# A change to a kernel

A Trainium2 kernel in raw Bass. Each change is traced through the code before it is run; then its result is given, and at the end why.

## The inputs

From the reference program:

~~~python
kernel_name = 'mk_gnn_preln_d2_gnn_r16_14cde9'
~~~

The reference program's inputs, by name, type and shape:

~~~text
x: float32 [3125, 256]
src: int32 [103125]
dst: int32 [103125]
edge_type_16: int32 [103125]
L0_gnn_W1: float32 [256, 256]
L0_gnn_b1: float32 [256]
L0_gnn_W2: float32 [256, 256]
L0_gnn_b2: float32 [256]
L0_gnn_W3: float32 [256, 256]
L0_gnn_b3: float32 [256]
L1_gnn_relvectors: float32 [16, 256]
L1_gnn_w_ih: float32 [768, 256]
L1_gnn_w_hh: float32 [768, 256]
L1_gnn_b_ih: float32 [768]
L1_gnn_b_hh: float32 [768]
~~~

## The kernel

This version passes the check below. Parts that the changes do not touch are left out, as marked.

~~~python
from contextlib import ExitStack
import concourse.bass as bass
from concourse import mybir
ALU = mybir.AluOpType
ACT = mybir.ActivationFunctionType
AX_X = mybir.AxisListType.X
F32, F16, I32 = mybir.dt.float32, mybir.dt.float16, mybir.dt.int32
RMAX = bass.bass_isa.ReduceOp.max
P = 128
EPS = 1e-5
BANK = 512
QUARTERS = 4
SUPER = QUARTERS * P
WINDOW = 20
# ... lines 15 to 26 left out
    def __init__(self, sem, by=1):
        self.sem, self.by, self.n = sem, by, 0
    def up(self):
        self.n += self.by
        return self.sem, self.by
# ... lines 32 to 34 left out
def program(nc, x, src, dst, rel, convs, relvec, w_ih_t, w_hh_t, b_ih, b_hh, x1_dram, table_dram, out):
    N, D = x.shape
    E = src.shape[0]
    R = relvec.shape[0]
    T = -(-N // P)
    TAIL = N - (T - 1) * P
    NS = -(-E // SUPER)
    Q = -(-NS // P)
# ... lines 43 to 46 left out
    CW = (N + WINDOW) // 2 * 2
    HALVES = D // P
# ... lines 49 to 59 left out
    SP, PE, DVE, ACTE, POOL = nc.sync, nc.tensor, nc.vector, nc.scalar, nc.gpsimd
    def rows(t):
        return P if t < T - 1 else TAIL
    with ExitStack() as ctx:
        def sb(name, shape, dt):
            return ctx.enter_context(nc.sbuf_tensor(name, shape, dt))
        def sem(name):
            return ctx.enter_context(nc.semaphore(name))
# ... lines 68 to 72 left out
        bias = [params[:, (2 * HALVES + i) * D:(2 * HALVES + i + 1) * D] for i in range(3)]
# ... lines 74 to 77 left out
        ident = sb("ident", [P, P], F32)
        ident16 = sb("ident16", [P, P], F16)
        ones16 = sb("ones16", [P, 1], F16)
        stats = sb("stats", [P, 2, 6], F32)
        moments = sb("moments", [P, T, 2], F32)
# ... lines 83 to 87 left out
        fours = sb("fours", [P, 8], F32)
        bounds = sb("bounds", [P, 8], F32)
        scales = sb("scales", [P, 8], F32)
        verdict = sb("verdict", [P, 1], F32)
        verdict_i = sb("verdict_i", [1, 1], I32)
        ps = ctx.enter_context(nc.psum_tensor("ps", [P, 8, BANK], F32))
        flat = count[:, :, :].rearrange("p t c -> p (t c)")
        at = [0]
# ... lines 96 to 113 left out
        asked = early(Q * QUARTERS).rearrange("p (q j) -> p q j", q=Q)
# ... lines 115 to 119 left out
        def aside(t, n, first=0):
            return count[:, t, ASIDE + first:ASIDE + first + n]
        ASIDES = 1 + 30 * (WINDOW - 1)
        EACH = QUARTERS * NS
        assert EACH % 2 == 0 and EACH // 2 <= BANK
        assert ASIDE > ASIDES and ASIDE + 2 * EACH <= CW and at[0] <= 6 * CW and WINDOW == 20 and T == 25
        rank_is = [aside(6 + w // 2, EACH, EACH * (w % 2)) for w in range(WINDOW)]
        low_of = [[aside(16 + 2 * q + i, WINDOW // 2 * P).rearrange("p (w k i) -> p w k i", k=P, i=2) for i in range(2)] for q in range(Q)]
        high_of = aside(20, WINDOW * Q * T).rearrange("p (w k i) -> p w k i", k=T, i=2)
        first_node = aside(21, 2 * Q, 4).bitcast(I32)
        steps_w, node_i, low_i, high_i = (
            aside(21, 2 * WINDOW * Q, 100 + 2 * WINDOW * Q * i).bitcast(I32).rearrange("p (q w) -> p q w", w=WINDOW)
            for i in range(4))
        low_h, high_h = (aside(22, WINDOW * Q, WINDOW * Q * i).rearrange("p (q w) -> p q w", w=WINDOW) for i in range(2))
        degree = aside(23, 8 * T).bitcast(F32).rearrange("p (i t) -> p i t", i=4)
# ... lines 135 to 141 stand in the diff
        h1 = node_a[:, :, :, :].rearrange("p t a d -> p (t a d)").bitcast(F32).rearrange("p (t d) -> p t d", t=T)
        flat_a, flat_b = (n[:, :, :, :].rearrange("p t a d -> p (t a d)") for n in (node_a, node_b))
        at_piece = [0]
        def piece(of, n, dt=F16):
# ... lines 146 to 150 left out
        rel_k, rank_k, span_k = (piece(flat_b, EACH) for _ in range(3))
        low_k, key_k = (piece(flat_b, EACH).rearrange("p (s j i) -> p s j i", j=QUARTERS, i=2) for _ in range(2))
# ... lines 153 to 178 left out
        AHEAD = len(x1_tile)
        H_BANK, RZ_BANK, N_BANK = 3, (4, 5), (6, 7)
# ... lines 181 to 184 left out
        XG = (T - 1) // 6
        assert (T - 1) % 6 == 0
        x_in = [sem(f"x_in{g}") for g in range(XG + 1)]
# ... lines 188 to 194 left out
        dve_seq, act_seq = Count(sem("dve_seq")), Count(sem("act_seq"))
# ... lines 196 to 201 left out
        def load_rows(engine, row, of, got):
            engine.dma_start(row[:, 0:Q - 1, :], of[0:whole * SUPER].rearrange("(q p e) -> p q e", p=P, e=SUPER)).then_inc(got, 16)
            engine.wait_ge(pads_set, PADS)
            for r0, r1 in ((0, rest // 16 * 16), (rest // 16 * 16, rest)):
                engine.dma_start(row[r0:r1, Q - 1, :], of[(whole + r0) * SUPER:(whole + r1) * SUPER].rearrange("(p e) -> p e", e=SUPER)).then_inc(got, 16)
            engine.dma_start(row[rest:rest + 1, Q - 1, 0:LEFT], of[FULL * SUPER:E].rearrange("(p e) -> p e", p=1)).then_inc(got, 16)
        def prepare_sp():
# ... lines 209 to 213 left out
            for g in range(XG):
                SP.dma_start(h1[:, g * 6:g * 6 + 6, :],
                             x[g * 6 * P:(g * 6 + 6) * P, :].rearrange("(t p) d -> p t d", p=P)).then_inc(x_in[g], 16)
            SP.dma_start(h1[0:TAIL, T - 1, :], x[(T - 1) * P:N, :]).then_inc(x_in[XG], 16)
        def load_params_sp():
            for i in range(2):
                SP.dma_start(weight[i], convs[i][0].rearrange("(f p) d -> p f d", p=P)).then_inc(w_in[i], 16)
            for i in range(3):
                SP.dma_start(bias[i], spread(convs[i][1])).then_inc(biases_in, 16)
        def prepare_pool():
            POOL.wait_ge(ident_zeroed, 1)
            POOL.affine_select(out=ident[:, :], in_=ident[:, :], compare_op=ALU.not_equal, fill=1.0,
                               base=0, pattern=[[-1, P]], channel_multiplier=1).then_inc(ident_made, 1)
            POOL.iota(iota_i[:, :], pattern=[[1, IOTA], [0, 2]], base=0, channel_multiplier=0).then_inc(iotas_made, 1)
            POOL.iota(steps_w, pattern=[[0, Q], [1, WINDOW]], base=0, channel_multiplier=0).then_inc(iotas_made, 1)
        def prepare_act():
# ... lines 230 to 233 left out
            ACTE.dma_start(next_row[:, 0:Q - 1],
                           dst[SUPER:(whole + 1) * SUPER].rearrange("(q p e) -> p q e", p=P, e=SUPER)[:, :, 0],
                           allow_slow_non_contiguous=True).then_inc(nexts_in, 16)
            ACTE.dma_start(next_row[0:rest, Q - 1:Q],
# ... lines 238 to 243 stand in the diff
            ACTE.wait_ge(types_in, 64)
            ACTE.activation(rel_r, rel_row, ACT.Copy).then_inc(rows_cast, 1)
            for bank, k in enumerate((low_k, rel_k, span_k, key_k, carry_k)):
                ACTE.wait_ge(rows_turned, bank + 1)
                turned = ps[:, bank, :].bitcast(F16).rearrange("p (j s) -> p j s", j=QUARTERS)[:, :, 0:NS]
                if k is carry_k:
                    ACTE.activation(k, turned[:, 0, :], ACT.Copy).then_inc(keys_out, 1)
                elif k is rel_k or k is span_k:
                    ACTE.activation(k.rearrange("p (s j) -> p j s", j=QUARTERS), turned, ACT.Copy).then_inc(keys_out, 1)
                else:
                    ACTE.activation(k.rearrange("p s j i -> p j s i"), turned.rearrange("p j (s i) -> p j s i", i=2),
                                    ACT.Copy).then_inc(keys_out, 1)
# ... lines 256 to 258 left out
        def prepare_dve():
            for pad, value in ((src_row[:, Q - 1, :], -1), (rel_row[:, Q - 1, :], -1), (next_row[:, :], N), (asked, 1.0), (not_asked, 0.0)):
                DVE.memset(pad, value).then_inc(pads_set, 1)
            DVE.memset(ident[:, :], 0.0).then_inc(ident_zeroed, 1)
            for j, (first, n) in enumerate(SPANS):
                DVE.memset(dst_row[:, Q - 1, j * P:(j + 1) * P], first).then_inc(pads_set, 1)
                DVE.memset(firsts_row[:, :, j:j + 1], float(first)).then_inc(pads_set, 1)
            for j, (first, n) in enumerate(SPANS):
                for r, limit in enumerate((first + n - 1, -first, -1 if j < QUARTERS - 1 else 0)):
# ... lines 268 to 276 left out
            DVE.memset(moments[:, :, :], 1.0).then_inc(*dve_seq.up())
# ... lines 278 to 287 left out
            DVE.tensor_copy(ident16[:, :], ident[:, :]).then_inc(ident16_made, 1)
            DVE.wait_ge(dst_in, 80)
            DVE.wait_ge(pads_set, PADS)
            DVE.tensor_tensor(origin, dst_row[:, :, 0:1].to_broadcast([P, Q, QUARTERS]), firsts_row,
                              ALU.add).then_inc(*dve_seq.up())
# ... lines 293 to 297 left out
            for j in range(0, QUARTERS, 2):
                both = slice(j * P, (j + 2) * P)
                DVE.scalar_tensor_tensor(out=key_r[:, :, both], in0=high_row[:, :, both], scalar=float(SPANS[j][1]),
                                         in1=span_r[:, :, both], op0=ALU.mult, op1=ALU.add).then_inc(rank_and_key, 1)
            DVE.wait_ge(nexts_in, 32)
            last = slice(SUPER - P, SUPER)
# ... lines 304 to 306 left out
            DVE.scalar_tensor_tensor(out=carry_r, in0=high_row[:, :, last], scalar=1.0, in1=shared_r,
                                     op0=ALU.add, op1=ALU.mult).then_inc(rank_and_key, 1)
# ... lines 309 to 315 left out
            DVE.tensor_reduce(broken_all[0:1, 0:1], chain[0:1, 0:NS - 1], AX_X, ALU.max).then_inc(*dve_seq.up())
# ... lines 317 to 325 left out
            DVE.tensor_reduce(row_max, parts, AX_X, ALU.max).then_inc(*dve_seq.up())
            DVE.tensor_reduce(row_min, parts, AX_X, ALU.min).then_inc(*dve_seq.up())
# ... lines 328 to 337 left out
            DVE.scalar_tensor_tensor(out=broken_rows, in0=broken_rows, scalar=0.0, in1=asked.unsqueeze(1).to_broadcast([P, 3, Q, QUARTERS]),
                                     op0=ALU.is_gt, op1=ALU.mult).then_inc(*dve_seq.up())
            DVE.wait_ge(*dve_seq.now)
            DVE.tensor_reduce(verdict[:, :], rules, AX_X, ALU.add).then_inc(verdict_summed, 1)
            DVE.wait_ge(judged, 1)
            DVE.tensor_copy(verdict_i[:, :], ps[0:1, 5, 0:1]).then_inc(verdict_in, 1)
        def prepare_pe():
            PE.wait_ge(ident16_made, 1)
            for bank, (row, ready, n) in enumerate(((low_r, rows_cast, 1), (rel_r, rows_cast, 2), (span_r, rank_and_key, 1),
# ... lines 347 to 349 left out
                for j in range(row.shape[2] // P):
                    for q in range(Q):
                        last = PE.transpose(quarter_bank[:, j, q * P:(q + 1) * P], row[:, q, j * P:(j + 1) * P], ident16[:, :])
                last.then_inc(rows_turned, 1)
            PE.wait_ge(verdict_summed, 1)
            PE.matmul(ps[0:1, 5, 0:1], verdict[:, :], ones[:, 0:1], start=True, stop=True).then_inc(judged, 1)
# ... lines 356 to 360 left out
        def inverse_root_act(src_ap, tmp):
            ACTE.wait_ge(root_due.sem, root_done.n + 1)
            ACTE.activation(tmp[0], src_ap, ACT.Sqrt).then_inc(*root_done.up())
# ... lines 364 to 375 left out
        x_stats, x_summed = sem("x_stats"), sem("x_summed")
# ... lines 377 to 426 left out
        def gru_h_act(order, i):
# ... lines 428 to 432 left out
            ACTE.activation(h_tile[slot][0:m, :], x1_tile[slot][0:m, :], ACT.Relu, bias=negmr[0:m, t:t + 1],
                            scale=rstd[0:m, t:t + 1]).then_inc(h_made, 1)
        def gru_turn_act(order, i):
# ... lines 436 to 439 left out
            ACTE.activation(h_t[i % 2][:, :, 0:m],
                            ps[:, H_BANK, 0:HALVES * P].rearrange("p (f n) -> p f n", f=HALVES)[:, :, 0:m],
                            ACT.Copy).then_inc(h_out, 1)
# ... lines 443 to 454 left out
        def gru_turn_pe(order, i):
# ... lines 456 to 459 left out
            for f in range(HALVES):
                turned = PE.transpose(ps[:, H_BANK, f * P:f * P + m], h_tile[i % AHEAD][0:m, f * P:(f + 1) * P], ident[0:m, 0:m])
            turned.then_inc(h_turned, 1)
        def gru_tile_pe(order, i, sums):
# ... lines 464 to 472 left out
            for n, (l, w, f) in enumerate([(sums[f], w_ih_sb, f) for f in range(HALVES)] +
                                          [(hs[f], w_hh_sb, f) for f in range(HALVES)]):
                done = PE.matmul(ps[0:m, rz, 0:2 * D], l, w[:, f, 0:2 * D], start=(n == 0), stop=(n == 2 * HALVES - 1))
            done.then_inc(rz_done, 1)
            for col, ls, w in ((0, sums, w_ih_sb), (D, hs, w_hh_sb)):
                for f in range(HALVES):
                    done = PE.matmul(ps[0:m, nn, col:col + D], ls[f], w[:, f, 2 * D:G], start=(f == 0), stop=(f == HALVES - 1))
# ... lines 480 to 482 left out
        def gru_tile_dve(order, i):
# ... lines 484 to 486 left out
            if i == 0:
                DVE.wait_ge(gru_b_in, 64)
                DVE.tensor_tensor(bias_rz, bias_rz, bias_rz2, ALU.add).then_inc(*dve_seq.up())
# ... lines 490 to 493 left out
            DVE.tensor_tensor(rz_gate[0:m, :], ps[0:m, rz, :], bias_rz[0:m, :], ALU.add).then_inc(biased, 1)
            DVE.wait_ge(n_done, i + 1)
            DVE.tensor_tensor(v, ps[0:m, nn, D:2 * D], bias_hn[0:m, :], ALU.add).then_inc(*dve_seq.up())
            DVE.wait_ge(*dve_seq.now)
            DVE.wait_ge(gates, i + 1)
            DVE.tensor_tensor(v, v, rz_gate[0:m, 0:D], ALU.mult).then_inc(*dve_seq.up())
            DVE.wait_ge(*dve_seq.now)
            DVE.tensor_tensor(v, ps[0:m, nn, 0:D], v, ALU.add).then_inc(n_sum, 1)
            DVE.wait_ge(n_sum, i + 1)
            DVE.tensor_tensor(v, v, bias_in[0:m, :], ALU.add).then_inc(n_due, 1)
# ... lines 504 to 506 left out
            DVE.tensor_tensor(h, h, rz_gate[0:m, D:2 * D], ALU.mult).then_inc(z_used, 1)
            DVE.tensor_tensor(v, v, x1_tile[slot][0:m, :], ALU.add).then_inc(*dve_seq.up())
            DVE.wait_ge(z_used, i + 1)
            DVE.wait_ge(*dve_seq.now)
            DVE.tensor_tensor(h, h, v, ALU.add).then_inc(result, 1)
        for engine in (SP, PE, DVE, ACTE, POOL):
            engine.wait_ge(verdict_in, 1)
        verdict_reg = nc.values_load(verdict_i[0:1, 0:1], min_val=0, max_val=3 * Q * QUARTERS * P + 3 + SETTLES)
        (hot_made, win_done, win_written, ranks_ready, counts_done, hist_due, degrees_done, factors_ready,
         table_high, table_ready, tile_looped, chunk_looped) = (sem(n) for n in (
# ... lines 517 to 523 stand in the diff
        early_in = [sem(f"early_in{g}") for g in range(len(RELOADS))]
        abs_made, abs_summed, small_maxed, small_reduced, scales_ready = (sem(n) for n in (
            "abs_made", "abs_summed", "small_maxed", "small_reduced", "scales_ready"))
        sums_done, sums_out, conv_done, conv_read, node_scaled, node_high, node_ready = (sem(n) for n in (
# ... lines 528 to 532 left out
        x_again = [sem(f"x_again{k}") for k in range(XS)]
        x1_out = [sem(f"x1_out{k}") for k in range(XS)]
        chunks = [0, NC - 1, *range(1, NC - 1)]
        tiles_of = {c: list(range(c * CHUNK // P, min((c + 1) * CHUNK // P, T))) for c in range(NC)}
# ... lines 537 to 548 stand in the diff
        HIGH_AT = LOW_AT + 2 * Q
        WEIGHT_AT = 28
        SCALE_AT = 33
        DEGREE_AT = 36
# ... lines 553 to 558 left out
        assert SCALE_AT + SCALE_STEPS <= FACTORS_AT < BEATS * ASIDES // (WINDOW - 1)
# ... lines 560 to 562 left out
        assert products_after[-1] == len(early_products)
        assert all(settled(u) < s for s, n in enumerate(products_after) for u, _, _ in early_products[:n])
        summed_at = [next(s for s in range(NS) if products_after[s] >= (u + 1) * 2 * T) for u in range(EARLY)]
        def out_slot(u):
# ... lines 567 to 574 stand in the diff
        shaped = [agg[:, 0, k * D:(k + 1) * D] for k in range(2)]
        staged = [agg[:, 1, k * D:(k + 1) * D].bitcast(F16).rearrange("p (a d) -> p a d", a=2) for k in range(2)]
        flat_dram = table_dram.rearrange("n d -> (n d)").bitcast(F16)
        def early_dram(first, end):
            size = P * 2 * D
            return flat_dram[first * size:end * size].rearrange("(t p d) -> p t d", p=P, d=2 * D)
        def window(s):
            return ps[:, s % RING, 0:KEYS].rearrange("p (t w) -> p t w", w=WINDOW)
# ... lines 583 to 587 left out
        def lanes(q):
            return min(P, NS - q * P)
        def build_pe():
# ... lines 591 to 594 left out
            for s in range(NS):
# ... lines 596 to 599 left out
                for j, (first, n) in enumerate(SPANS):
# ... lines 601 to 605 left out
                    def relations():
                        PE.matmul(ps[:, s % RING, last_tile + first:last_tile + first + n], rel_window(g, s % SMALL, j),
# ... lines 608 to 611 left out
                    else:
                        relations()
                        if s + 1 < NS:
                            PE.matmul(ps[:, (s + 1) % RING, last_tile:last_tile + 1], rel_window(g, s % SMALL, j),
# ... lines 616 to 622 left out
                if s == WEIGHT_AT // BEATS + 1:
                    PE.wait_ge(hist_due, 2)
                    for w in range(WINDOW):
                        for q in range(Q):
                            part, pair = divmod(w, WINDOW // 2)
                            last = PE.matmul(HIST, low_of[q][part][0:lanes(q), pair // 2, :, pair % 2],
                                             high_of[0:lanes(q), (q * WINDOW + w) // 2, :, w % 2],
                                             start=(w == 0 and q == 0), stop=(w == WINDOW - 1 and q == Q - 1), skip_group_check=True)
                    last.then_inc(degrees_done, 1)
                for u, t, part in early_products[issued:products_after[s]]:
                    early_product_pe(u, t, part)
                issued = products_after[s]
# ... lines 635 to 661 stand in the diff
                m = rows(t)
                if t == 0:
# ... lines 664 to 670 stand in the diff
                    last = PE.matmul(weighed(t)[0:m, :], turned_x(t)[:, f, 0:m], w_early[0][:, f, :], start=(f == 0), stop=(f == HALVES - 1))
# ... lines 672 to 678 stand in the diff
                                         skip_group_check=True)
                last.then_inc(abs_summed, 1)
        def early_product_pe(u, t, part):
            k, m = rows(t), rows(u)
# ... lines 683 to 689 left out
            last = PE.matmul(out_slot(u)[0:m, :], count[0:k, t, u * P:u * P + m], node_a[0:k, t, part, :],
                             start=(t == 0 and part == 0), stop=(t == T - 1 and part == 1), skip_group_check=True)
            if t == T - 1 and part == 1:
                last.then_inc(conv_done, 1)
# ... lines 694 to 697 left out
        def loops(op, first=0, end=T, engine=DVE):
            step = CW + P
            full = min(end, T - 1)
            diagonal = flat[:, first * step:first * step + (full - first) * step].rearrange("p (t c) -> p t c", c=step)[:, :, 0:P]
            done = engine.tensor_tensor(diagonal, diagonal, ident16[:, :].unsqueeze(1).to_broadcast([P, full - first, P]), op)
            if end == T:
                done.then_inc(*dve_seq.up())
                tail = count[0:TAIL, T - 1, (T - 1) * P:N]
                done = DVE.tensor_tensor(tail, tail, ident16[0:TAIL, 0:TAIL], op)
            return done
        def build_dve():
# ... lines 709 to 711 left out
            DVE.tensor_scalar(padding, rel_sj[:, NS - 1, :], 0.0, 64.0, ALU.is_lt, ALU.mult).then_inc(*dve_seq.up())
# ... lines 713 to 715 left out
            for m in range(PAIRS):
# ... lines 717 to 724 left out
                elif s0 + BATCH < NS:
# ... lines 726 to 732 left out
                if m == 0:
                    DVE.tensor_tensor(rank_sj, span_sj, firsts.unsqueeze(1).to_broadcast([P, NS, QUARTERS]), ALU.add).then_inc(*dve_seq.up())
                    DVE.wait_ge(*dve_seq.now)
                    DVE.tensor_tensor(rank_sj[:, NS - 1, :], rank_sj[:, NS - 1, :], padding, ALU.add).then_inc(*dve_seq.up())
# ... lines 737 to 743 left out
                            out_low_dve(u)
            DVE.wait_ge(win_written, NS)
            loops(ALU.add, EARLY).then_inc(chunk_looped, 1)
        def beside_dve(beat):
# ... lines 748 to 754 stand in the diff
                x_stats_dve(beat)
            if beat and beat % SUMS_AT == 0 and beat <= XG * 6:
                x_sums_dve(beat - SUMS_AT, beat)
            if beat == VARIANCE_AT:
# ... lines 759 to 764 left out
            if beat == NODES_AT:
                DVE.wait_ge(iotas_made, 2)
                for q in range(Q):
                    DVE.tensor_tensor(node_i[:, q, :], steps_w[:, q, :], first_node[:, q:q + 1].to_broadcast([P, WINDOW]),
                                      ALU.add).then_inc(*dve_seq.up())
# ... lines 770 to 782 left out
            if beat == WEIGHT_AT:
                DVE.wait_ge(*dve_seq.now)
                DVE.wait_ge(counts_done, 1)
                for q in range(Q):
                    some = high_of[0:lanes(q), q * WINDOW // 2:(q + 1) * WINDOW // 2, :, :]
                    cnt = CNT[0:lanes(q), q * WINDOW:(q + 1) * WINDOW].rearrange("p (w i) -> p w i", i=2)
                    DVE.tensor_tensor(some, some, cnt.unsqueeze(2).to_broadcast([lanes(q), WINDOW // 2, T, 2]), ALU.mult).then_inc(hist_due, 1)
# ... lines 790 to 795 stand in the diff
                inverse_root_dve(degree[:, 3, :], dinv[:, :], [degree[:, i, :] for i in range(3)], 2)
                DVE.wait_ge(scales_ready, 1)
                DVE.tensor_scalar(dscale[:, :], dinv[:, :], scales[:, 0:1], 0.5, ALU.mult, ALU.mult).then_inc(*dve_seq.up())
                DVE.wait_ge(*dve_seq.now)
                DVE.tensor_tensor(newt[:, 0, :], rstd[:, :], dscale[:, :], ALU.mult).then_inc(factors_ready, 1)
                DVE.tensor_scalar(newt[:, 1, :], dinv[:, :], scales[:, 3:4], None, ALU.mult).then_inc(*dve_seq.up())
                DVE.wait_ge(factors_ready, 1)
                DVE.tensor_scalar(dscale[:, :], dinv[:, :], scales[:, 0:1], None, ALU.mult).then_inc(*dve_seq.up())
                DVE.wait_ge(*dve_seq.now)
            t = beat - LOW_PART_AT
            if 0 <= t < T:
                m = rows(t)
                DVE.wait_ge(table_high, t + 1)
                DVE.scalar_tensor_tensor(out=node_a[0:m, t, 1, :], in0=weighed(t)[0:m, :], scalar=newt[0:m, 0, t:t + 1], in1=node_a[0:m, t, 0, :],
                                         op0=ALU.mult, op1=ALU.subtract).then_inc(table_ready, 1)
        def small_max_dve():
# ... lines 812 to 841 stand in the diff
            else:
                DVE.wait_ge(*dve_seq.now)
                DVE.tensor_scalar(scales[:, 3:6].bitcast(I32), bounds[:, 4:7].bitcast(I32), float(-14 * one), None,
                                  ALU.add).then_inc(scales_ready, 1)
        def out_table(u):
            return staged[u % 2] if u < EARLY else node_b[:, u, :, :]
        def out_bias_dve(u):
# ... lines 849 to 853 left out
            DVE.scalar_tensor_tensor(out=work[k][0:m, :], in0=out_slot(u)[0:m, :], scalar=newt[0:m, 1, u:u + 1], in1=xt[1][0:m, :],
                                     op0=ALU.mult, op1=ALU.add).then_inc(conv_read, 1)
        def out_shape_act(u):
# ... lines 857 to 860 left out
            ACTE.activation(shaped[k][0:m, :], work[k][0:m, :], ACT.Relu, scale=dscale[0:m, u:u + 1]).then_inc(node_scaled, 1)
# ... lines 862 to 864 left out
            ACTE.activation(out_table(u)[0:m, 0, :], shaped[k][0:m, :], ACT.Copy).then_inc(node_high, 1)
# ... lines 866 to 869 left out
        def build_act():
# ... lines 871 to 873 left out
            for s in range(NS):
# ... lines 875 to 880 left out
                ACTE.activation(to, window(s), ACT.Copy).then_inc(win_written, 1)
# ... lines 882 to 886 left out
        def beside_act(beat):
            if beat == 6:
                ACTE.wait_ge(small_in, 48)
                ACTE.activation(small_abs, small_early, ACT.Abs).then_inc(abs_made, 1)
            if beat in (4, 5):
                i = beat - 4
# ... lines 893 to 912 stand in the diff
                inverse_root_act(degree[:, 3, :], [degree[:, i, :] for i in range(3)])
            t = beat - WEIGH_AT
            if 0 <= t < T:
                m = rows(t)
                ACTE.wait_ge(x_weighted, t + 1)
                if t == 0:
                    ACTE.wait_ge(factors_ready, 1)
                ACTE.activation(node_a[0:m, t, 0, :], weighed(t)[0:m, :], ACT.Copy, scale=newt[0:m, 0, t:t + 1]).then_inc(table_high, 1)
        def build_sp():
# ... lines 922 to 934 left out
            for g, (first, end) in enumerate(RELOADS):
# ... lines 936 to 938 left out
            for i in (1, 2):
                SP.dma_start(bias[i], spread(convs[i][1])).then_inc(biases_in, 16)
        H_LAYER = HALVES * NC
        def sums_pe(h, nodes, c, f, tail_rows, ready_at, between):
# ... lines 943 to 948 left out
            for n, t in enumerate([*sources, T - 1]):
# ... lines 950 to 952 left out
                for part in range(2):
                    last = PE.matmul(ps[:, b, 0:cols], nodes[0:k, t, part, f * P:(f + 1) * P],
                                     count[0:k, t, c * CHUNK:c * CHUNK + cols],
                                     start=(n == 0 and part == 0), stop=(n == T - 1 and part == 1))
                if n == T - 1:
                    last.then_inc(sums_done, 1)
                between(n)
        def conv_pe(j, i, t, at_col, sums):
            m, b = rows(t), 4 + j % 4
            PE.wait_ge(conv_read, j - 3)
            for f in range(HALVES):
                done = PE.matmul(ps[0:m, b, 0:D], sums[:, f, at_col:at_col + m], weight[i % 2][:, f, :], start=(f == 0),
# ... lines 965 to 970 left out
        def layers_pe():
            PE.wait_ge(win_written, NS)
            PE.wait_ge(chunk_looped, 1)
            for u in range(EARLY, T):
                m = rows(u)
                PE.wait_ge(conv_read, u - OUT_SLOTS + 1)
                for t in range(T):
                    k = rows(t)
                    for part in range(2):
                        last = PE.matmul(out_slot(u)[0:m, :], count[0:k, t, u * P:u * P + m], node_a[0:k, t, part, :],
                                         start=(t == 0 and part == 0), stop=(t == T - 1 and part == 1))
                last.then_inc(conv_done, 1)
# ... lines 983 to 1019 left out
        def node_factor_dve(i):
            DVE.tensor_scalar(dscale[:, :], dinv[:, :], scales[:, i:i + 1], None, ALU.mult).then_inc(*dve_seq.up())
# ... lines 1022 to 1068 left out
        def norm_dve(i, c):
            tiles = tiles_of[c]
            cols = slice(tiles[0], tiles[-1] + 1)
            for t in tiles:
# ... lines 1073 to 1079 left out
                DVE.scalar_tensor_tensor(out=work[k][0:m, :], in0=ps[0:m, 4 + j % 4, 0:D], scalar=dinv[0:m, t:t + 1],
                                         in1=bias[2][0:m, :], op0=ALU.mult, op1=ALU.add).then_inc(conv_read, 1)
                DVE.wait_ge(conv_read, j + 1)
                DVE.wait_ge(x_again[slot], 16 * (n // XS + 1))
                DVE.tensor_tensor(x1, x1, work[k][0:m, :], ALU.add).then_inc(x1_added, 1)
# ... lines 1085 to 1087 left out
                DVE.bn_aggr(moments[0:m, t, :], stats[0:m, k, :]).then_inc(*dve_seq.up())
                DVE.wait_ge(*dve_seq.now)
            DVE.tensor_scalar(newt[:, 3, cols], moments[:, cols, 1], EPS, None, ALU.add).then_inc(*root_due.up())
            inverse_root_dve(newt[:, 3, cols], rstd[:, cols], [newt[:, q, cols] for q in range(3)], root_due.n)
            DVE.scalar_tensor_tensor(out=negmr[:, cols], in0=moments[:, cols, 0], scalar=-1.0, in1=rstd[:, cols],
                                     op0=ALU.mult, op1=ALU.mult).then_inc(*dve_seq.up())
            DVE.wait_ge(*dve_seq.now)
            DVE.tensor_scalar(newt[:, 0, cols], rstd[:, cols], scales[:, 2:3], None, ALU.mult).then_inc(*dve_seq.up())
            DVE.tensor_scalar(newt[:, 1, cols], negmr[:, cols], scales[:, 2:3], None, ALU.mult).then_inc(norm_ready, 1)
# ... lines 1097 to 1100 left out
        def node_high_act(j, t, nodes_next):
            m, k = rows(t), t % 2
            ACTE.wait_ge(node_scaled, j + 1)
            ACTE.activation(nodes_next[0:m, t, 0, :], scaled[k][0:m, :], ACT.Copy).then_inc(node_high, 1)
        def sums_act(h, to, cols, inverse_scale):
            ACTE.wait_ge(sums_done, h + 1)
            ACTE.activation(to[:, 0:cols], ps[:, h % AGG_RING, 0:cols], ACT.Copy, scale=inverse_scale).then_inc(sums_out, 1)
        def layers_act():
# ... lines 1109 to 1122 left out
            ACTE.activation(node_b[relation, T - 1, 0, :], xt[0][relation, :], ACT.Copy, scale=scales[relation, 2:3]).then_inc(rel_high, 1)
# ... lines 1124 to 1138 left out
            for i, c in enumerate(chunks):
                for f in range(HALVES):
# ... lines 1141 to 1144 left out
                    sums_act(h0 + HALVES * i + f, gru_sums[i % 2][f], min(CHUNK, N - c * CHUNK), scales[:, 5:6])
# ... lines 1146 to 1150 left out
        def norm_act(c):
            tiles = tiles_of[c]
            cols = slice(tiles[0], tiles[-1] + 1)
            inverse_root_act(newt[:, 3, cols], [newt[:, q, cols] for q in range(3)])
            ACTE.wait_ge(norm_ready, chunks.index(c) + 1)
            for t in tiles:
# ... lines 1157 to 1159 left out
                ACTE.activation(scaled[k][0:m, :], x_tile[n % XS][0:m, :], ACT.Relu, bias=newt[0:m, 1, t:t + 1],
                                scale=newt[0:m, 0, t:t + 1]).then_inc(x1_shaped, 1)
                ACTE.wait_ge(x1_shaped, n + 1)
                ACTE.activation(node_b[0:m, t, 0, :], scaled[k][0:m, :], ACT.Copy).then_inc(node_high, 1)
        def layers_sp():
# ... lines 1165 to 1185 left out
            for k in range(XS):
                SP.wait_ge(x1_out[k], 16 * len(range(k, T, XS)))
            gru_begin_sp(order)
            for n in range(T):
# ... lines 1190 to 1195 stand in the diff
            for u in range(EARLY):
                POOL.wait_ge(win_written, settled(u))
                loops(ALU.add, u, u + 1, POOL).then_inc(tile_looped, 1)
        counts_of_both = (dve_seq, act_seq, root_due, root_done)
# ... lines 1200 to 1212 left out
        at[0] = 0
        node_iota = early(N)
        hot = early(N)
        sums = early(HALVES * N).rearrange("p (f n) -> p f n", f=HALVES)
# ... lines 1217 to 1231 left out
        def settle(engine):
            engine.wait_ge(*pe_seq.now)
            engine.wait_ge(*dve_seq.now)
            engine.wait_ge(*act_seq.now)
# ... lines 1236 to 1247 left out
        def block_pool(k, layer, table, relations):
            if table is not None:
                POOL.wait_ge(source_here, 16)
                POOL.sem_inc(source_here, -16)
                POOL.indirect_dma_start(out=message[0:k, :], out_offset=None, in_=table,
                                        in_offset=bass.IndirectOffsetOnAxis(ap=source_id[0:k, 0:1], axis=0)).then_inc(message_here[layer].sem, 16)
            if relations:
                POOL.wait_ge(relation_here, 16)
                POOL.sem_inc(relation_here, -16)
                POOL.indirect_dma_start(out=relation_row[0:k, :], out_offset=None, in_=relvec,
                                        in_offset=bass.IndirectOffsetOnAxis(ap=relation_id[0:k, 0:1], axis=0)).then_inc(row_here.sem, 16)
        def block_pe(k, nth, f, layer, table, relations):
            PE.wait_ge(hot_here, 1)
            PE.sem_inc(hot_here, -1)
            if table is None:
                for t in range(T):
                    m = rows(t)
                    last = PE.matmul(ps[0:m, 0, t:t + 1], hot[0:k, t * P:t * P + m], ones_g[0:k, 0:1], start=False,
                                     stop=False, skip_group_check=True)
            else:
                PE.wait_ge(message_here[layer].sem, nth * 16 + (message_here[layer].n + 16))
                for c, start, cols in banks:
                    last = PE.matmul(ps[:, c, 0:cols], message[0:k, f * P:(f + 1) * P], hot[0:k, start:start + cols],
                                     start=False, stop=False, skip_group_check=True)
            if relations:
                PE.wait_ge(row_here.sem, nth * 16 + (row_here.n + 16))
                for c, start, cols in banks:
                    last = PE.matmul(ps[:, c, 0:cols], relation_row[0:k, f * P:(f + 1) * P], hot[0:k, start:start + cols],
                                     start=False, stop=False, skip_group_check=True)
            last.then_inc(block_done, 1)
# ... lines 1278 to 1292 left out
        def sum_all(layer, nodes, with_loops, relations):
# ... lines 1294 to 1297 left out
            POOL.wait_ge(*table_out.now)
            for f in range(HALVES):
# ... lines 1300 to 1305 left out
                if with_loops:
                    for t in range(T):
                        m, c = rows(t), t * P // BANK
                        PE.matmul(ps[:, c, t * P - c * BANK:t * P - c * BANK + m], nodes[0:m, t, f * P:(f + 1) * P],
                                  ident[0:m, 0:m], start=False, stop=False, skip_group_check=True).then_inc(*pe_seq.up())
# ... lines 1311 to 1315 left out
        def product_pe(t, w):
            settle(PE)
            for f in range(HALVES):
                last = PE.matmul(ps[0:rows(t), 7, 0:D], sums[:, f, t * P:t * P + rows(t)], w[:, f, :], start=(f == 0),
# ... lines 1320 to 1456 left out
~~~

## The check

Each version is built for the chip and then run in the instruction-level simulator with its race detector on. The run must end, and the outputs must be finite and agree with the reference within bounds. A version can fail by a data race, a semaphore race, a deadlock, NaN or inf, wrong values, a read of memory that it has not written, or a refusal by the build. The simulator fills memory that was never written with NaN and refuses most reads of bytes that still belong to an earlier tile. The race detector takes semaphore waits and drains, with what follows from them, as order. Queue order serves between TensorE's matmuls and transposes, except in the row-tile case below; on another engine it does not order a compute instruction's write after an earlier compute instruction's read, whatever the distance. It also counts as data races, when nothing orders them, two engines on one PSUM bank and 32-partition quadrant, reads included; two matmuls from different row tiles of one tiling mode into one bank and quadrant; and two Pool instructions in which different Q7 cores both read or both write the same 16 partitions, the cores being counted from each operand's start partition. A wait on an engine's compute instruction covers its earlier compute instructions. Most reads of SBUF or PSUM bytes last written under another tensor's name are refused, padding included.

## Change 1, to the kernel above

~~~diff
--- before.py
+++ after.py
@@ -135,7 +135,8 @@
         w_early = [aside(i, 2 * HALVES * D).bitcast(F32).rearrange("p (f d) -> p f d", f=HALVES) for i in range(2)]
         small_early, small_abs = (aside(i, 2 * (2 * HALVES + R * D // P)).bitcast(F32) for i in (2, 3))
         bias_early, rel_early = small_early[:, 0:2 * HALVES].rearrange("p (i f) -> p i f", i=2), small_early[:, 2 * HALVES:]
-        picks, counts_t = aside(4, 2 * WINDOW - 1), aside(5, EACH)
+        COUNT_ROWS = 32 + WINDOW
+        picks, counts_t = aside(4, 2 * COUNT_ROWS - 1), aside(5, EACH // 2).rearrange("p (s j) -> p s j", j=2)
         padding = aside(21, QUARTERS)
         firsts = aside(24, QUARTERS)
         x_raw = aside(24, 2 * T * 6, 8).bitcast(F32).rearrange("p (t k) -> p t k", k=6)
@@ -238,6 +239,7 @@
                            dst[whole * SUPER + 1:FULL * SUPER + 1].rearrange("(p e) -> p e", e=SUPER)[:, SUPER - 1:SUPER],
                            allow_slow_non_contiguous=True).then_inc(nexts_in, 16)
             ACTE.dma_start(asked[rest:rest + 1, Q - 1, LAST_FULL:QUARTERS], not_asked[0:1, LAST_FULL:QUARTERS]).then_inc(asked_in, 16)
+            ACTE.activation(scales[:, 7:8], asked[:, 0, 0:1], ACT.Sqrt).then_inc(*act_seq.up())
             load_rows(ACTE, rel_row, rel, types_in)
             ACTE.wait_ge(low_split, 1)
             ACTE.activation(low_r, low_row, ACT.Copy).then_inc(rows_cast, 1)
@@ -517,7 +519,8 @@
              "hot_made", "win_done", "win_written", "ranks_ready", "counts_done", "hist_due", "degrees_done",
              "factors_ready", "table_high", "table_ready", "tile_looped", "chunk_looped"))
         w_early_in, bias1_in, small_in = [sem(f"w_early_in{i}") for i in range(2)], sem("bias1_in"), sem("small_in")
-        x_centred, x_turned, x_turned_out, x_weighted = (sem(n) for n in ("x_centred", "x_turned", "x_turned_out", "x_weighted"))
+        x_turned, x_turned_out, x_weighted = (sem(n) for n in ("x_turned", "x_turned_out", "x_weighted"))
+        x_centred = [sem(f"x_centred{i}") for i in range(2)]
         ranks_counted, counts_out, columns_read = sem("ranks_counted"), sem("counts_out"), sem("columns_read")
         early_stored = [sem(f"early_stored{k}") for k in range(2)]
         RELOADS = [(first, min(first + 6, EARLY)) for first in range(0, EARLY, 6)]
@@ -537,12 +540,14 @@
         order = [t for c in chunks for t in tiles_of[c]]
         place = {t: i for i, t in enumerate(order)}
         done_before = [sum(len(tiles_of[c]) for c in chunks[:i]) for i in range(NC + 1)]
-        SCALE_STEPS = 7
+        SCALE_STEPS = 6
         SUMS_AT = 6
         CENTRE_AT = 6
         TURN_AT = 8
         COUNTS_AT = 24
-        COLUMNS_AT = 25
+        COLUMNS_AT = 7
+        COLUMNS_OUT_AT = 16
+        LATER_TURNS = 8
         VARIANCE_AT = T + 1
         NODES_AT = WINDOW
         LOW_AT = NODES_AT + 1
@@ -567,8 +572,11 @@
             return ps[:, RING + u % OUT_SLOTS, 0:D]
         def turned_x(t):
             return h1[:, t, :].rearrange("p (f n) -> p f n", f=HALVES)
-        counts_bank = (5, 7)
-        CNT, HIST, TURNED = ps[:, 5, 0:WINDOW * Q], ps[:, 5, WINDOW * Q:WINDOW * Q + T], ps[:, 6, 0:D].rearrange("p (f n) -> p f n", f=HALVES)
+        RANKS = ps[0:COUNT_ROWS, 5, 0:EACH // 2].rearrange("p (s j) -> p s j", j=2)
+        CNT, HIST = ps[:, 5, 0:WINDOW * Q], ps[:, 5, WINDOW * Q:WINDOW * Q + T]
+        def turned(t):
+            bank = 6 if t <= LATER_TURNS else 6 + t % 2
+            return ps[:, bank, 0:D].rearrange("p (f n) -> p f n", f=HALVES)
         COLUMNS = ps[:, 7, :].rearrange("p (i d) -> p i d", i=2)
         def weighed(t):
             return ps[:, 5 + t % 3, 0:D]
@@ -635,27 +643,31 @@
         def beside_pe(beat):
             if beat < WINDOW:
                 PE.wait_ge(ranks_ready, beat + 2)
-                for h, bank in enumerate(counts_bank):
-                    last = PE.matmul(ps[0:WINDOW, bank, 0:EACH // 2], picks[:, WINDOW - 1 - beat:2 * WINDOW - 1 - beat],
-                                     rank_is[beat][:, h * EACH // 2:(h + 1) * EACH // 2], start=(beat == 0), stop=(beat == WINDOW - 1))
+                ranks = rank_is[beat].rearrange("p (s j) -> p s j", j=QUARTERS)
+                for h in range(2):
+                    row = 32 * h + beat
+                    last = PE.matmul(RANKS, picks[:, COUNT_ROWS - 1 - row:2 * COUNT_ROWS - 1 - row], ranks[:, :, 2 * h:2 * h + 2],
+                                     start=(beat == 0 and h == 0), stop=(beat == WINDOW - 1 and h == 1))
                 if beat == WINDOW - 1:
                     last.then_inc(ranks_counted, 1)
             if beat == COUNTS_AT:
-                PE.wait_ge(counts_out, 2)
+                PE.wait_ge(counts_out, 1)
                 for q in range(Q):
                     for j in range(QUARTERS):
-                        last = PE.matmul(CNT[0:lanes(q), q * WINDOW:(q + 1) * WINDOW],
-                                         counts_t[0:WINDOW, :].rearrange("p (s j) -> p s j", j=QUARTERS)[:, q * P:q * P + lanes(q), j],
-                                         ident16[0:WINDOW, 0:WINDOW], start=(j == 0), stop=(j == QUARTERS - 1))
+                        some = slice(j // 2 * 32, j // 2 * 32 + WINDOW)
+                        last = PE.matmul(CNT[0:lanes(q), q * WINDOW:(q + 1) * WINDOW], counts_t[some, q * P:q * P + lanes(q), j % 2],
+                                         ident16[some, some], start=(j == 0), stop=(j == QUARTERS - 1))
                 last.then_inc(counts_done, 1)
             t = beat - TURN_AT
             if 0 <= t < T:
                 m = rows(t)
-                PE.wait_ge(x_centred, t + 1)
+                PE.wait_ge(x_centred[t % 2], t // 2 + 1)
+                if t == LATER_TURNS + 1:
+                    PE.wait_ge(columns_read, 1)
                 if t:
-                    PE.wait_ge(x_turned_out, t)
+                    PE.wait_ge(x_turned_out, t if t <= LATER_TURNS else t - 1)
                 for f in range(HALVES):
-                    last = PE.transpose(TURNED[:, f, 0:m], h1[0:m, t, f * P:(f + 1) * P], ident[0:m, 0:m])
+                    last = PE.transpose(turned(t)[:, f, 0:m], h1[0:m, t, f * P:(f + 1) * P], ident[0:m, 0:m])
                 last.then_inc(x_turned, 1)
             t = beat - WEIGH_AT
             if 0 <= t < T:
@@ -664,7 +676,6 @@
                     PE.wait_ge(w_early_in[0], 16)
                     PE.wait_ge(x_turned_out, T)
                     PE.wait_ge(root_due.sem, 2)
-                    PE.wait_ge(columns_read, 1)
                 elif t >= 3:
                     PE.wait_ge(table_ready, t - 2)
                 for f in range(HALVES):
@@ -672,7 +683,6 @@
                 last.then_inc(x_weighted, 1)
             if beat == COLUMNS_AT:
                 PE.wait_ge(abs_made, 2)
-                PE.wait_ge(counts_out, 2)
                 for i in range(2):
                     for f in range(HALVES):
                         last = PE.matmul(COLUMNS[:, i, :], xt[0][:, 0:P], agg[:, i, f * D:(f + 1) * D], start=(f == 0), stop=(f == HALVES - 1),
@@ -748,7 +758,7 @@
             if beat == 0:
                 DVE.memset(picks, 0.0).then_inc(*dve_seq.up())
                 DVE.wait_ge(*dve_seq.now)
-                DVE.memset(picks[:, WINDOW - 1:WINDOW], 1.0).then_inc(ranks_ready, 1)
+                DVE.memset(picks[:, COUNT_ROWS - 1:COUNT_ROWS], 1.0).then_inc(ranks_ready, 1)
             if beat < WINDOW:
                 DVE.tensor_scalar(rank_is[beat], rank_k, float(beat), None, ALU.is_equal).then_inc(ranks_ready, 1)
             if beat < T:
@@ -790,6 +800,8 @@
             if beat == DEGREE_AT:
                 DVE.wait_ge(degrees_done, 1)
                 DVE.tensor_scalar(degree[:, 3, :], HIST, 1.0, None, ALU.add).then_inc(*root_due.up())
+            if beat == COLUMNS_OUT_AT:
+                columns_max_dve()
             if SCALE_AT <= beat < SCALE_AT + SCALE_STEPS:
                 scale_dve(beat - SCALE_AT)
             if beat == FACTORS_AT:
@@ -812,30 +824,30 @@
             DVE.wait_ge(abs_made, 3)
             DVE.tensor_reduce(bounds[:, 4:6], small_abs[:, 0:2 * HALVES].rearrange("p (i f) -> p i f", i=2), AX_X, ALU.max).then_inc(small_maxed, 1)
             DVE.tensor_reduce(bounds[:, 6:7], small_abs[:, 2 * HALVES:], AX_X, ALU.max).then_inc(small_maxed, 1)
+        def columns_max_dve():
+            DVE.wait_ge(abs_summed, 1)
+            DVE.tensor_reduce(fours[:, 0:2], COLUMNS, AX_X, ALU.max).then_inc(columns_read, 1)
         def scale_dve(step):
             TOP = 16.0
             one = 1 << 23
             if step == 0:
-                DVE.wait_ge(abs_summed, 1)
-                DVE.tensor_reduce(fours[:, 0:2], COLUMNS, AX_X, ALU.max).then_inc(columns_read, 1)
-            elif step == 1:
                 DVE.wait_ge(small_reduced, 1)
                 DVE.wait_ge(columns_read, 1)
                 DVE.scalar_tensor_tensor(out=bounds[:, 0:1], in0=fours[:, 0:1], scalar=TOP, in1=fours[:, 2:3],
                                          op0=ALU.mult, op1=ALU.add).then_inc(*dve_seq.up())
                 DVE.tensor_scalar(bounds[:, 2:3], fours[:, 4:5], TOP, None, ALU.max).then_inc(*dve_seq.up())
-            elif step == 2:
+            elif step == 1:
                 DVE.wait_ge(*dve_seq.now)
                 DVE.scalar_tensor_tensor(out=bounds[:, 1:2], in0=fours[:, 1:2], scalar=bounds[:, 0:1], in1=fours[:, 3:4],
                                          op0=ALU.mult, op1=ALU.add).then_inc(*dve_seq.up())
-            elif step == 3:
+            elif step == 2:
                 DVE.wait_ge(*dve_seq.now)
                 DVE.tensor_scalar(bounds[:, 0:2], bounds[:, 0:2], 1.0, None, ALU.max).then_inc(*dve_seq.up())
-            elif step == 4:
+            elif step == 3:
                 DVE.wait_ge(*dve_seq.now)
                 DVE.tensor_scalar(bounds[:, 4:7].bitcast(I32), bounds[:, 0:3].bitcast(I32), 0x7F800000, None,
                                   ALU.bitwise_and).then_inc(*dve_seq.up())
-            elif step == 5:
+            elif step == 4:
                 DVE.wait_ge(*dve_seq.now)
                 DVE.tensor_scalar(scales[:, 0:3].bitcast(I32), bounds[:, 4:7].bitcast(I32), -1.0, float((2 * 127 + 14) * one),
                                   ALU.mult, ALU.add).then_inc(*dve_seq.up())
@@ -893,20 +905,18 @@
                 ACTE.wait_ge(w_early_in[i], 16)
                 ACTE.activation(agg[:, i, :].rearrange("p (f d) -> p f d", f=HALVES), w_early[i], ACT.Abs).then_inc(abs_made, 1)
             t = beat - CENTRE_AT
-            if 0 <= t < T:
+            if 0 <= t < T and t % 2 == 0:
                 m = rows(t)
                 ACTE.wait_ge(x_summed, min(t // 6, XG) + 1)
-                ACTE.activation(h1[0:m, t, :], h1[0:m, t, :], ACT.Identity, bias=moments[0:m, t, 0:1], scale=2.0).then_inc(x_centred, 1)
+                ACTE.activation(h1[0:m, t, :], h1[0:m, t, :], ACT.Identity, bias=moments[0:m, t, 0:1], scale=2.0).then_inc(x_centred[0], 1)
             t = beat - TURN_AT
             if 0 <= t < T:
                 m = rows(t)
                 ACTE.wait_ge(x_turned, t + 1)
-                ACTE.activation(turned_x(t)[:, :, 0:m], TURNED[:, :, 0:m], ACT.Relu).then_inc(x_turned_out, 1)
+                ACTE.activation(turned_x(t)[:, :, 0:m], turned(t)[:, :, 0:m], ACT.Relu).then_inc(x_turned_out, 1)
             if beat == WINDOW - 2:
                 ACTE.wait_ge(ranks_counted, 1)
-                for h, bank in enumerate(counts_bank):
-                    ACTE.activation(counts_t[0:WINDOW, h * EACH // 2:(h + 1) * EACH // 2], ps[0:WINDOW, bank, 0:EACH // 2],
-                                    ACT.Copy).then_inc(counts_out, 1)
+                ACTE.activation(counts_t[0:COUNT_ROWS, :, :], RANKS, ACT.Copy).then_inc(counts_out, 1)
             if beat == VARIANCE_AT - AHEAD_ACT:
                 x_root_act()
             if beat == DEGREE_AT - AHEAD_ACT:
@@ -1190,6 +1200,10 @@
                 gru_tile_sp(order, n)
             gru_end_sp()
         def fast_pool():
+            for t in range(1, T, 2):
+                m = rows(t)
+                POOL.wait_ge(x_summed, min(t // 6, XG) + 1)
+                POOL.tensor_scalar(h1[0:m, t, :], h1[0:m, t, :], 2.0, moments[0:m, t, 0:1], ALU.mult, ALU.add).then_inc(x_centred[1], 1)
             POOL.wait_ge(small_maxed, 2)
             POOL.partition_all_reduce(fours[:, 2:5], bounds[:, 4:7], P, RMAX).then_inc(small_reduced, 1)
             POOL.wait_ge(ident16_made, 1)
~~~

### Trace

1. Hunks in order.
- a. `picks` widens to 2·52−1 = 103 columns. `counts_t` becomes [P, EACH/2] as (s, j=2).
- b. New ScalarE `Sqrt` in `prepare_act`: reads `asked[:, 0, 0:1]`, writes `scales[:, 7:8]`, increments `act_seq`.
- c. `x_centred` becomes two semaphores.
- d. `SCALE_STEPS` 6, `COLUMNS_AT` 7, `COLUMNS_OUT_AT` 16, `LATER_TURNS` 8.
- e. `RANKS` = bank 5, partitions 0:52. `turned(t)` is bank 6 for t ≤ 8, then 6 + t%2.
- f. PE: rank matmuls all go into `RANKS`. `CNT` matmuls take operands from partition 0 or 32. The transpose waits change.
- g. PE drops `columns_read` at weigh t = 0 and `counts_out` at `COLUMNS_AT`.
- h. DVE: the one-column of `picks` moves. `columns_max_dve` runs at beat 16. Scale steps are renumbered.
- i. ACT centres even tiles only, reads `turned(t)`, and makes one `counts_t` copy.
- j. Pool centres odd tiles.

2. Hunk a, space. `aside(4, 103)` and `aside(5, EACH//2)` are smaller than `rank_is` (2·EACH per tile), which the assert bounds by `CW`. EACH = 4·NS exceeds 512 because Q ≥ 2 (`row[:, 0:Q-1, :]`). Both fit. The memset at beat 0 covers all 103 columns and is followed by a `dve_seq` wait.

3. Hunk b. Is the read of `asked` ordered after its write?
- The writer is `DVE.memset(pad, value).then_inc(pads_set, 1)` for `(asked, 1.0)`.
- The only printed ScalarE wait on `pads_set` is inside `load_rows`, and `load_rows(ACTE, rel_row, ...)` comes after the `Sqrt`.
- The unchanged DMA one line above writes `asked` and reads `not_asked`, both memset under `pads_set`. That DMA passes the race detector, so ACT already holds that order at this point; the wait itself is in the left-out lines 230 to 233 or nearby.
- The DMA writes `asked[rest, Q-1, LAST_FULL:4]`. The `Sqrt` reads q = 0, and Q−1 ≠ 0, so the bytes are disjoint.
- The printed lines touch `scales` columns 0:6 only, and sqrt(1.0) is finite.
- `act_seq` is a `Count`, so the new increment raises `n`. Its users at lines 1200 to 1212 are left out.
- The read is ordered.

4. Hunks e and f, ranks.
- Beat 0, h = 0: row 0, `picks[:, 51:103]`, so the one lands in output row 0.
- Beat 19, h = 1: row 51, `picks[:, 0:52]`, output row 51.
- Beat 5, h = 1: row 37, `picks[:, 14:66]`, and column 51 sits at offset 37.
- Rows 0..19 hold quarters 0 and 1, rows 32..51 hold quarters 2 and 3, and rows 20..31 hold zero.
- One `start` at (0, 0) covers both quadrants over 2·NS ≤ 512 columns. All these matmuls have K = 128.
- ACT copies rows 0:52 after `ranks_counted`. One increment gives `counts_out` = 1, which matches the PE wait. This group is sound.

5. Hunk f, `CNT` at beat 24. The operands are `counts_t[some, ...]` and `ident16[some, some]`.

| j | `some` | K | output |
|---|---|---|---|
| 0 | 0:20 | 20 | `CNT[0:lanes(q), q*20:(q+1)*20]` |
| 1 | 0:20 | 20 | same |
| 2 | 32:52 | 20 | same |
| 3 | 32:52 | 20 | same |

- The arithmetic is right: `ident16[32:52, 32:52]` is a 20×20 identity, and row 32 + w maps to column w.
- The Trainium skill, TensorE: Matmul & The Clock Gate, says the row tile position follows from where the operands start in SBUF, and that small-K operands at partitions 32i land in distinct row groups and run concurrently.
- So j = 0, 1 run on row tile 0 and j = 2, 3 on row tile 32. Both have K = 20 and M = `lanes(q)`, so the tiling mode is the same.
- All four write bank 5 on the same partitions and columns. For q = 0 that is all four quadrants, since lanes(0) = 128.

6. Does anything order j = 1 before j = 2?
- The loop body is the single `PE.matmul`. The only waits are `PE.wait_ge(counts_out, 1)` before both loops, and the only increment is `last.then_inc(counts_done, 1)` after them. The whole block is printed in the diff.
- The check accepts queue order between TensorE's matmuls and transposes except across row tiles of one tiling mode in one bank and quadrant, and counts exactly this pair as a race.
- The Trainium skill, PSUM — Partial Sum Buffer, says different row tiles must not access one bank at the same time, that software has to synchronise them, and that two such writes into one bank and quadrant collided when measured.
- Before the change every j used rows 0:20, a single row tile. The change creates the unordered pair at q = 0, j = 1 → 2, and again at j = 3 → next q's j = 0. It occurs on every schedule.

7. Hunks e to g, bank 7.
- Beat 7: the `COLUMNS` matmuls wait on `abs_made` ≥ 2. In ACT's order, beats 4 and 5 give the first two increments and beat 6 the third. The ranks have left bank 7, so the dropped `counts_out` wait guards nothing.
- Beat 16: DVE reads bank 7 after `abs_summed`.
- Beat 17, t = 9: the first transpose into bank 7 waits on `columns_read` ≥ 1.
- That PE wait comes earlier in the queue than weigh t = 0, which waits on `x_turned_out` ≥ T, so the wait removed there is covered.
- Whether `xt[0][:, 0:P]` is written before beat 7 is decided in left-out lines.

8. Turn ring.
- t = 8 uses bank 6 and waits for 8 reads.
- t = 9 uses bank 7 and waits for 8.
- t = 10 uses bank 6 and waits for 9, which includes tile 8.
- t = 11 uses bank 7 and waits for 10, which includes tile 9.
- t = 24 uses bank 6 and waits for 23, which includes tile 22.
- ACT reads bank t only after `x_turned` ≥ t+1, while PE may be writing the other bank. There is no overlap.

9. Hunks i and j, centring.
- Even t = 24 waits on `x_centred[0]` ≥ 13, and ACT makes 13 increments. Odd t = 23 waits on `x_centred[1]` ≥ 12, and Pool makes 12.
- Pool computes 2·h + moment, the same as the `Identity` form. Its operands are fp32 in SBUF starting at partition 0, so each core stays on its own partitions, and the odd tiles are disjoint.
- Each Pool instruction is guarded by the same `x_summed` count as ACT's.
- Could the delay deadlock? Pool now reaches `small_maxed` and the `tile_looped` adds only after `x_summed` ≥ 4, which DVE produces at beat 24. Where PE waits on `tile_looped` relative to that beat is left out. `small_reduced` is first needed at beat 33.

10. Scale steps. Steps 0 to 4 plus the `else` make six, at beats 33 to 38. Step 0 keeps its waits on `small_reduced` and `columns_read`. `fours[:, 0:2]` is written at beat 16 and Pool writes `fours[:, 2:5]`, so they are disjoint.

11. Weighing. The certain fault is the `CNT` group of steps 5 and 6: row tiles 0 and 32 write bank 5 with only queue order between them. The open points in steps 7 and 9 depend on left-out lines and are only possible. The forecast is a data race reported at the beat-24 matmuls.

Verdict before the run: it fails with a data race (chance of passing: 10 in 100).

### Result

The version failed with a data race.

~~~text
PsumBankConflict: PSUM bank conflict (core 0): PE WRITE(ps) and the earlier PE WRITE(ps) both use PSUM bank 5, partitions 0-31, and nothing orders them: the earlier instruction is PE instruction #193 and engine PE is only synchronized with PE instructions through #177. PSUM collision: two Tensor Engine matmuls from different row tiles (stationary operands at SBUF partitions 0 and 32, tiling mode 32x128) write the same PSUM bank quadrant (partitions 0-127 and 0-127) without ordering. The PE array runs different row tiles of one tiling mode concurrently; on trn2 this is NRT error 1004 (PSUM_COLLISION) at 4 or more fp32 columns per matmul and silently wrong sums at 1-2 columns.
Prior Instruction I-494 :  PE Matmult out=[dt.float32@ps_set+2560:[[4096, 128], [1, 20]]] in=[dt.float16@ident16_set:[[128, 20], [1, 20]], dt.float16@count_set+17225:[[78600, 20], [2, 128]]] start_tensor_calc=False stop_tensor_calc=False tile_size=(32, 128) tile_position=(0, 0) 
Current Instruction I-495 :  PE Matmult out=[dt.float32@ps_set+2560:[[4096, 128], [1, 20]]] in=[dt.float16@ident16_set+4128:[[128, 20], [1, 20]], dt.float16@count_set+2532424:[[78600, 20], [2, 128]]] start_tensor_calc=False stop_tensor_calc=False tile_size=(32, 128) tile_position=(32, 0) 
~~~

## Trying a fix

Steps 5 and 6 found it: the message's positions (0, 0) and (32, 0) in bank 5 are the `CNT` matmuls j = 1 and j = 2. Starting every operand at partition 0 with K = 52 leaves one row tile; the `ident16` columns in `some` still choose the half.

~~~diff
--- before.py
+++ after.py
@@ -656,6 +656,6 @@
                     for j in range(QUARTERS):
                         some = slice(j // 2 * 32, j // 2 * 32 + WINDOW)
-                        last = PE.matmul(CNT[0:lanes(q), q * WINDOW:(q + 1) * WINDOW], counts_t[some, q * P:q * P + lanes(q), j % 2],
-                                         ident16[some, some], start=(j == 0), stop=(j == QUARTERS - 1))
+                        last = PE.matmul(CNT[0:lanes(q), q * WINDOW:(q + 1) * WINDOW], counts_t[0:COUNT_ROWS, q * P:q * P + lanes(q), j % 2],
+                                         ident16[0:COUNT_ROWS, some], start=(j == 0), stop=(j == QUARTERS - 1))
                 last.then_inc(counts_done, 1)
             t = beat - TURN_AT
~~~

All `CNT` matmuls now start at partition 0 with K = 52, so queue order serves. Rows 20 to 31 of `counts_t` are copied zeros, and the other half's rows meet zeros of `ident16`, so the sums stay right. The run stopped at this pair, so a later fault could still show, likeliest around Pool's reads of `moments` or its wait order, which rest on left-out lines. That risk is moderate. Chance of passing: 78 in 100.

The patched version passed the check.

The run confirms that, with each `CNT` operand starting at partition 0 and K = 52, the race detector reports nothing more, and the outputs agree; the patched version was not run on a chip. It cures the fault: one row tile is left and no wait is added. The `RANKS` layout and the rest of the change stay. The forecast's worry about Pool and `moments` did not come true in this run. The printed lines show no second place to mend.

## Why change 1 failed

The rule that decides the case is in the message and in the Trainium skill, PSUM — Partial Sum Buffer: different row tiles of one tiling mode must not write one bank and quadrant at once, and software has to order them. The passing kernel's loop read `counts_t[0:WINDOW, :]` for every j, one row tile, where queue order served.

A chip would be harmed by the failing version (not run): each matmul writes 20 fp32 columns, and message and page both give error 1004 from 4 columns up.

The trace in hindsight. Steps 5 and 6 decided it, naming q = 0, j = 1 → 2, the pair in the message. Step 3 rested on left-out lines for the ScalarE wait on `pads_set` and the users of `act_seq`, step 7 for the writer of `xt[0][:, 0:P]`, step 9 for the PE wait on `tile_looped`. The patched version keeps the `Sqrt`, `COLUMNS_AT = 7` and the Pool centring loop unchanged, so its pass closes these doubts in the simulator only, and only on the path that ran. The repeat that step 6 names, j = 3 to the next q's j = 0, was not reached by the failing run; the patched version has no operand starting at partition 32 in that loop.

To carry over. When a change moves some small-K matmul operands to another start partition, such as 32, list the row tile of each matmul that writes the same PSUM bank and quadrant. Where two of these writes come from different row tiles of one tiling mode, put a semaphore wait between them, give them separate banks or quadrants, or start the operands of both at one partition, as the patch does.
